# A change to a kernel

A Trainium2 kernel in raw Bass. Each change is traced through the code before it is run; then its result is given, and at the end why.

## The inputs

From the reference program:

~~~python
kernel_name = 'mk_gnn_ffn_d1_gnn_r32_29fac0'
~~~

The reference program's inputs, by name, type and shape:

~~~text
x: float32 [3125, 256]
src: int32 [50000]
dst: int32 [50000]
edge_weight: float32 [50000]
L0_gnn_W: float32 [256, 256]
L0_gnn_b: float32 [256]
L0_ffn_sW1: float32 [256, 256]
L0_ffn_sb1: float32 [256]
L0_ffn_sW2: float32 [256, 128]
L0_ffn_sb2: float32 [128]
L0_ffn_sW3: float32 [128, 256]
L0_ffn_sb3: float32 [256]
L0_ffn_eW1: float32 [4, 256, 128]
L0_ffn_eb1: float32 [4, 128]
L0_ffn_eW2: float32 [4, 128, 64]
L0_ffn_eb2: float32 [4, 64]
L0_ffn_eW3: float32 [4, 64, 256]
L0_ffn_eb3: float32 [4, 256]
L0_ffn_gW: float32 [256, 4]
L0_ffn_gb: float32 [4]
~~~

## The kernel

This version passes the check below.

~~~python
from contextlib import ExitStack
import concourse.bass as bass
from concourse import mybir
P = 128
F32 = mybir.dt.float32
BF16 = mybir.dt.bfloat16
I32 = mybir.dt.int32
ALU = mybir.AluOpType
ACT = mybir.ActivationFunctionType
AX_X = mybir.AxisListType.X
LN_EPS = 1e-5
N_NODES, N_EDGES, D = 3125, 50000, 256
KD = D // P
N_TILES = -(-N_NODES // P)
TAIL = N_NODES - (N_TILES - 1) * P
PAIR = 2 * P
N_PAIRS = N_NODES // PAIR
N_CHUNKS = -(-N_EDGES // P)
TAIL_EDGES = N_EDGES - (N_CHUNKS - 1) * P
STEP = 8
BATCH = 8
PER_PAIR = PAIR // STEP
BATCHES = PER_PAIR // BATCH
COLS = -(-N_CHUNKS // BATCH) * BATCH
MARGIN = 44
WINDOW = STEP + 2 * MARGIN
LAST_CHUNKS = N_CHUNKS - N_PAIRS * PER_PAIR
LOW = -(-MARGIN // STEP)
CARRY = STEP * (max(LOW, LAST_CHUNKS) - 1) + STEP + MARGIN
SUMS = PAIR + CARRY
E = 4
H1 = 6
GEN = 4
assert N_EDGES == N_NODES * P // STEP and COLS % GEN == 0 and SUMS <= 512
assert LOW < LAST_CHUNKS <= BATCH and CARRY >= TAIL
def build(nc, x, ends, ends_tail, wgt, wgt_tail, gnn_wt, gnn_b, sw1, ew1, b1,
          sw2, ew2, b2, sw3, ew3, b3, gate_w, gate_b, out, force_general=False):
    table = nc.dram_tensor("normalised_rows", [N_NODES, D], F32)
    with ExitStack() as ctx:
        def sb(name, shape, dt=F32):
            return ctx.enter_context(nc.sbuf_tensor(name, shape, dt))
        def bank(name):
            return ctx.enter_context(nc.psum_tensor(name, [P, 512], F32))
        def sem(name):
            return ctx.enter_context(nc.semaphore(name))
        x_sb = sb("x_sb", [P, N_TILES, D])
        xn_all = sb("xn_all", [P, N_TILES, D])
        stats0 = sb("stats0", [P, N_TILES, 6])
        mv0 = sb("mv0", [P, N_TILES, 2])
        std0 = sb("std0", [P, N_TILES])
        rstd0 = sb("rstd0", [P, N_TILES])
        row_stats = sb("row_stats", [P, PER_PAIR, 6])
        row_mv = sb("row_mv", [P, PER_PAIR, 2])
        row_std = sb("row_std", [P, PER_PAIR])
        row_rstd = sb("row_rstd", [P, PER_PAIR])
        row_shift = sb("row_shift", [P, PER_PAIR])
        shift0 = sb("shift0", [P, N_TILES])
        eps = sb("eps", [P, 1])
        ends_all = sb("ends_all", [P, COLS, 2], I32)
        src_all, dst_i = ends_all[:, :, 0], ends_all[:, :, 1]
        dst_f = sb("dst_f", [P, COLS])
        rel_all = sb("rel_all", [P, COLS])
        w_all = sb("w_all", [P, COLS])
        starts = sb("starts", [P, COLS])
        away = sb("away", [P, COLS])
        away_max = sb("away_max", [P, 1])
        farthest = sb("farthest", [1, 1])
        flag = sb("flag", [1, 1], I32)
        src_now = sb("src_now", [P, 2, PER_PAIR], I32)
        rel_now = sb("rel_now", [P, 2, PER_PAIR])
        w_now = sb("w_now", [P, 2, PER_PAIR])
        rows = sb("rows", [P, PER_PAIR, D])
        select = sb("select", [P, PER_PAIR, WINDOW])
        ident = sb("ident", [P, P])
        iota = sb("iota", [P, P])
        before = sb("before", [P, E, E])
        owner = sb("owner", [E + 1, 2, P])
        zero_l = sb("zero_l", [1, P], BF16)
        zero_r = sb("zero_r", [1, 512], BF16)
        gnn_wt_sb = sb("gnn_wt_sb", [P, KD, D])
        gnn_b_sb = sb("gnn_b_sb", [P, D])
        sw1_sb = sb("sw1_sb", [P, KD, D])
        ew1_sb = sb("ew1_sb", [P, KD, E, P])
        b1_sb = sb("b1_sb", [P, H1])
        sw2_sb = sb("sw2_sb", [P, KD, P])
        ew2_sb = sb("ew2_sb", [P, E, P])
        b2_sb = sb("b2_sb", [P, 3])
        sw3_sb = sb("sw3_sb", [P, D])
        ew3_sb = sb("ew3_sb", [P, 2, D])
        b3_sb = sb("b3_sb", [E + 1, D])
        gate_w_sb = sb("gate_w_sb", [P, KD, E])
        gate_b_sb = sb("gate_b_sb", [P, E])
        sums = [sb(f"sums{k}", [P, KD, SUMS]) for k in range(2)]
        x1 = sb("x1", [P, 2, D])
        stats = sb("stats", [P, 2, 6])
        mv = sb("mv", [P, 2, 2])
        std = sb("std", [P, 2])
        rstd = sb("rstd", [P, 2])
        xn = sb("xn", [P, 2, D])
        xt = sb("xt", [P, KD, PAIR])
        logit = sb("logit", [P, 2, E])
        top = sb("top", [P, 2])
        low = sb("low", [P, 2, E])
        ex = sb("ex", [P, 2, E])
        total = sb("total", [P, 2])
        inv = sb("inv", [P, 2])
        gate = sb("gate", [P, 2, E])
        gtop = sb("gtop", [P, 2])
        glow = sb("glow", [P, 2, E])
        gex = sb("gex", [P, 2, E])
        ahead = sb("ahead", [P, 2, E, E])
        tied = sb("tied", [P, 2, E, E])
        rank = sb("rank", [P, 2, E])
        kept = sb("kept", [P, 2, E])
        ktotal = sb("ktotal", [P, 2])
        kinv = sb("kinv", [P, 2])
        mix = sb("mix", [P, 2, E + 1])
        mix_t = sb("mix_t", [E + 1, PAIR])
        h1 = sb("h1", [P, H1, PAIR])
        h2 = sb("h2", [P, 3, PAIR])
        y = sb("y", [P, 2, D])
        agg_all = sb("agg_all", [P, KD, N_TILES * P])
        agg_ps = [ctx.enter_context(nc.psum_tensor(f"agg{k}_ps", [P, KD, 512], F32)) for k in range(2)]
        tok_ps = bank("tok_ps")
        mid_ps = bank("mid_ps")
        hid_ps = [bank(f"hid{k}_ps") for k in range(2)]
        experts2_ps, shared2_ps = hid_ps
        gen_select = select[:, :, :].rearrange("p j n -> p (j n)")[:, 0:GEN * P].rearrange(
            "p (j n) -> p j n", j=GEN)
        def by_half(t):
            return t[:, :].rearrange("p (k n) -> p k n", k=2)
        LG = 0
        MT = P
        s_x = [sem(f"s_x{g}") for g in range(7)]
        s_ends = sem("s_ends")
        s_edges = sem("s_edges")
        s_w = sem("s_w")
        s_pad = sem("s_pad")
        s_const = sem("s_const")
        s_stats0 = sem("s_stats0")
        s_var0 = sem("s_var0")
        s_std0 = sem("s_std0")
        s_rstd0 = sem("s_rstd0")
        s_shift0 = sem("s_shift0")
        s_normed = sem("s_normed")
        s_normed_v = sem("s_normed_v")
        s_row_stats = sem("s_row_stats")
        s_row_var = sem("s_row_var")
        s_row_std = sem("s_row_std")
        s_row_rstd = sem("s_row_rstd")
        s_row_shift = sem("s_row_shift")
        s_row_normed = sem("s_row_normed")
        s_edge = sem("s_edge")
        s_resid = sem("s_resid")
        s_table = sem("s_table")
        s_away = sem("s_away")
        s_away_t = sem("s_away_t")
        s_flag = sem("s_flag")
        s_src = sem("s_src")
        s_staged = sem("s_staged")
        s_rows = [sem(f"s_rows{j}") for j in range(PER_PAIR)]
        s_select = [sem(f"s_select{b}") for b in range(BATCHES)]
        s_used = [sem(f"s_used{b}") for b in range(BATCHES)]
        s_summed = sem("s_summed")
        s_copied = sem("s_copied")
        s_combined = sem("s_combined")
        steps_of_pair = (
            "lin x1 stats var std rstd xn turned xt logits h1a h1b h1 l2 h2 mix mix_turned spread mixt mixed end y "
            "logit top low ex total inv gate gtop ahead tied tied_before glow gex order rank kept "
            "ktotal kinv").split()
        s = {n: sem("ffn_" + n) for n in steps_of_pair}
        s_l1 = [sem(f"s_l1_{k}") for k in range(3)]
        s_held = {n: sem(f"s_held_{n}") for n in ("pool", "pe", "dve")}
        s_out = sem("s_out")
        s_gen_rows = [sem(f"s_gen_rows{j}") for j in range(GEN)]
        s_gen_idx = sem("s_gen_idx")
        s_gen_rel = sem("s_gen_rel")
        s_gen_sel = sem("s_gen_sel")
        s_gen_sum = sem("s_gen_sum")
        s_gen_add = sem("s_gen_add")
        groups = [(4 * g, 4) for g in range(6)] + [(N_TILES - 1, 1)]
        N_LOADS = 16
        block = ctx.enter_context(nc.Block())
        def tile_shape(tiles):
            return (2, P, PAIR) if tiles == 2 else (1, TAIL, TAIL)
        @block.sync
        def _(sp):
            sp.dma_start(ends_all[:, 0:N_CHUNKS - 1, :], ends).then_inc(s_ends, 16)
            sp.dma_start(w_all[:, 0:N_CHUNKS - 1], wgt).then_inc(s_edges, 16)
            for g, (t0, n) in enumerate(groups):
                if n == 4:
                    sp.dma_start(x_sb[:, t0:t0 + n, :],
                                 x[t0 * P:(t0 + n) * P, :].rearrange("(t p) d -> p t d", p=P)
                                 ).then_inc(s_x[g], 16)
                else:
                    sp.dma_start(x_sb[0:TAIL, t0, :], x[t0 * P:N_NODES, :]).then_inc(s_x[g], 16)
            for g, (t0, n) in enumerate(groups):
                sp.wait_ge(s_normed, g + 1)
                sp.wait_ge(s_normed_v, min(g + 1, 6))
                if n == 4:
                    sp.dma_start(table[t0 * P:(t0 + n) * P, :].rearrange("(t p) d -> p t d", p=P),
                                 xn_all[:, t0:t0 + n, :]).then_inc(s_table, 16)
                else:
                    sp.dma_start(table[t0 * P:N_NODES, :], xn_all[0:TAIL, t0, :]).then_inc(s_table, 16)
            def load(dst_ap, src_ap):
                sp.dma_start(dst_ap, src_ap).then_inc(s_w, 16)
            sp.wait_ge(s_pad, 6)
            load(gnn_b_sb[:, :], gnn_b.to_broadcast([P, D]))
            load(gnn_wt_sb[:, :, :], gnn_wt.rearrange("(k p) n -> p k n", p=P))
            load(gate_w_sb[:, :, :], gate_w.rearrange("(k p) n -> p k n", p=P))
            load(gate_b_sb[:, :], gate_b.to_broadcast([P, E]))
            load(sw1_sb[:, :, :], sw1.rearrange("(k p) n -> p k n", p=P))
            load(ew1_sb[:, :, :, :], ew1)
            for e in range(E):
                half = 64 * (e % 2)
                load(ew2_sb[:, e, half:half + 64], ew2[e])
            load(b1_sb[:, :], b1)
            load(sw2_sb[:, :, :], sw2.rearrange("(k p) n -> p k n", p=P))
            load(b2_sb[:, :], b2)
            load(sw3_sb[:, :], sw3)
            load(ew3_sb[:, :, :], ew3)
            load(b3_sb[:, :], b3)
            def store(q, tiles):
                sp.wait_ge(s["y"], q + 1)
                if tiles == 2:
                    sp.dma_start(out[bass.ds(q * PAIR, PAIR), :].rearrange("(t p) d -> p t d", p=P),
                                 y[:, :, :]).then_inc(s_out, 16)
                else:
                    sp.dma_start(out[N_PAIRS * PAIR:N_NODES, :], y[0:TAIL, 0, :]).then_inc(s_out, 16)
            with sp.Fori(0, N_PAIRS) as q:
                store(q, 2)
            store(N_PAIRS, 1)
            sp.wait_ge(s_out, 16 * (N_PAIRS + 1))
        @block.gpsimd
        def _(pool):
            pool.iota(starts[:, :], pattern=[[STEP, COLS]], base=-MARGIN, channel_multiplier=0,
                      allow_small_or_imprecise_dtypes=True).then_inc(s_const, 1)
            pool.iota(iota[:, :], pattern=[[1, P]], base=0, channel_multiplier=0,
                      allow_small_or_imprecise_dtypes=True).then_inc(s_const, 1)
            pool.memset(ident[:, :], 0.0).then_inc(s_const, 1)
            pool.memset(before[:, :, :], 1.0).then_inc(s_const, 1)
            pool.memset(owner[:, :, :], 1.0).then_inc(s_const, 1)
            pool.wait_ge(s_const, 5)
            pool.affine_select(out=ident[:, :], in_=ident[:, :], compare_op=ALU.not_equal, fill=1.0,
                               base=0, pattern=[[-1, P]], channel_multiplier=1).then_inc(s_const, 1)
            pool.affine_select(out=before[:, :, :], in_=before[:, :, :], compare_op=ALU.is_gt,
                               fill=0.0, base=0, pattern=[[1, E], [-1, E]],
                               channel_multiplier=0).then_inc(s_const, 1)
            pool.affine_select(out=owner[:, :, :], in_=owner[:, :, :], compare_op=ALU.is_ge,
                               fill=0.0, base=0, pattern=[[P, 2], [1, P]],
                               channel_multiplier=-64).then_inc(s_const, 1)
            pool.wait_ge(s_const, 8)
            pool.affine_select(out=owner[:, :, :], in_=owner[:, :, :], compare_op=ALU.is_ge,
                               fill=0.0, base=63, pattern=[[-P, 2], [-1, P]],
                               channel_multiplier=64).then_inc(s_const, 1)
            pool.wait_ge(s_src, 1)
            for j in range(PER_PAIR):
                pool.indirect_dma_start(
                    rows[:, j, :], None, x[:, :],
                    bass.IndirectOffsetOnAxis(ap=src_now[:, 0, j:j + 1], axis=0)
                ).then_inc(s_rows[j], 16)
            pool.wait_ge(s_table, 16 * len(groups))
            pool.wait_ge(s_flag, 1)
            def gather_pair(i, parity, chunks=PER_PAIR):
                pool.wait_ge(s_staged, i + 1)
                pool.sem_inc(s_held["pool"], 1)
                for j in range(chunks):
                    if j % BATCH == 0:
                        pool.wait_ge(s_used[j // BATCH], i)
                        pool.sem_inc(s_held["pool"], 1)
                    pool.indirect_dma_start(
                        rows[:, j, :], None, table[:, :],
                        bass.IndirectOffsetOnAxis(ap=src_now[:, parity, j:j + 1], axis=0)
                    ).then_inc(s_rows[j], 16)
            with pool.If(pool.value_load(flag[0:1, 0:1], min_val=0, max_val=1)):
                for j in range(GEN):
                    pool.wait_ge(s_rows[j], 16)
                with pool.Fori(0, COLS // GEN) as g:
                    pool.wait_ge(s_gen_idx, g + 1)
                    pool.sem_inc(s_held["pool"], 1)
                    for j in range(GEN):
                        pool.indirect_dma_start(
                            rows[:, j, :], None, table[:, :],
                            bass.IndirectOffsetOnAxis(ap=src_now[:, 0, j:j + 1], axis=0)
                        ).then_inc(s_gen_rows[j], 16)
            with pool.Else():
                gather_pair(1, 1)
                with pool.Fori(2, N_PAIRS, 2) as i:
                    gather_pair(i, 0)
                    gather_pair(i + 1, 1)
                gather_pair(N_PAIRS, 0, LAST_CHUNKS)
        @block.scalar
        def _(act):
            act.wait_ge(s_pad, 2)
            act.dma_start(ends_all[0:TAIL_EDGES, N_CHUNKS - 1:N_CHUNKS, :],
                          ends_tail).then_inc(s_edges, 16)
            act.dma_start(w_all[0:TAIL_EDGES, N_CHUNKS - 1:N_CHUNKS], wgt_tail).then_inc(s_edges, 16)
            act.wait_ge(s_pad, 7)
            for g, (t0, n) in enumerate(groups):
                r = P if n == 4 else TAIL
                act.wait_ge(s_var0, g + 1)
                act.activation(std0[0:r, t0:t0 + n], mv0[0:r, t0:t0 + n, 1], ACT.Sqrt,
                               bias=eps[0:r, :]).then_inc(s_std0, 1)
                act.wait_ge(s_shift0, g + 1)
                for t in range(t0, t0 + min(n, 3)):
                    last = act.activation(xn_all[0:r, t, :], x_sb[0:r, t, :], ACT.Identity,
                                          bias=shift0[0:r, t:t + 1], scale=rstd0[0:r, t:t + 1])
                last.then_inc(s_normed, 1)
            def normalise_rows(b):
                c = slice(b * BATCH, (b + 1) * BATCH)
                act.wait_ge(s_row_var, b + 1)
                act.activation(row_std[:, c], row_mv[:, c, 1], ACT.Sqrt,
                               bias=eps[:, :]).then_inc(s_row_std, 1)
                act.wait_ge(s_row_shift, b + 1)
                for j in range(b * BATCH, (b + 1) * BATCH):
                    last = act.activation(rows[:, j, :], rows[:, j, :], ACT.Identity,
                                          bias=row_shift[:, j:j + 1], scale=row_rstd[:, j:j + 1])
                last.then_inc(s_row_normed, 1)
            def copy_sums(q, parity):
                act.wait_ge(s_summed, q + 1)
                if not (isinstance(q, int) and q == 0):
                    act.wait_ge(s["lin"], q)
                act.activation(sums[parity][:, :, :], agg_ps[parity][:, :, 0:SUMS],
                               ACT.Copy).then_inc(s_copied, 1)
            def ffn(q, tiles):
                T, r, tok = tile_shape(tiles)
                first = isinstance(q, int) and q == 0
                n = q + 1
                act.wait_ge(s["var"], n)
                act.activation(std[0:r, 0:T], mv[0:r, 0:T, 1], ACT.Sqrt,
                               bias=eps[0:r, :]).then_inc(s["std"], 1)
                act.wait_ge(s["turned"], n)
                if not first:
                    act.wait_ge(s_l1[2], q)
                act.activation(xt[:, :, 0:tok], by_half(mid_ps)[:, :, 0:tok],
                               ACT.Copy).then_inc(s["xt"], 1)
                act.wait_ge(s["low"], n)
                act.activation(ex[0:r, 0:T, :], low[0:r, 0:T, :], ACT.Exp).then_inc(s["ex"], 1)
                if not first:
                    act.wait_ge(s["l2"], q)
                def relu1(k):
                    act.wait_ge(s_l1[k], n)
                    for m in (2 * k, 2 * k + 1):
                        last = act.activation(h1[:, m, 0:tok], by_half(hid_ps[k % 2])[:, m % 2, 0:tok],
                                              ACT.Relu, bias=b1_sb[:, m:m + 1])
                    last.then_inc(s[("h1a", "h1b", "h1")[k]], 1)
                relu1(0)
                act.wait_ge(s["glow"], n)
                act.activation(gex[0:r, 0:T, :], glow[0:r, 0:T, :], ACT.Exp).then_inc(s["gex"], 1)
                relu1(1)
                relu1(2)
                act.wait_ge(s["l2"], n)
                if not first:
                    act.wait_ge(s["end"], q)
                act.activation(h2[:, 0, 0:tok], shared2_ps[:, 0:tok], ACT.Relu, bias=b2_sb[:, 0:1])
                for k in range(2):
                    last = act.activation(h2[:, 1 + k, 0:tok], by_half(experts2_ps)[:, k, 0:tok],
                                          ACT.Relu, bias=b2_sb[:, 1 + k:2 + k])
                last.then_inc(s["h2"], 1)
            act.wait_ge(s_flag, 1)
            with act.If(act.value_load(flag[0:1, 0:1], min_val=0, max_val=1)):
                ffn(0, 2)
                with act.Fori(1, N_PAIRS) as q:
                    ffn(q, 2)
                ffn(N_PAIRS, 1)
            with act.Else():
                for b in range(BATCHES):
                    normalise_rows(b)
                copy_sums(0, 0)
                ffn(0, 2)
                with act.Fori(1, N_PAIRS - 1, 2) as q:
                    copy_sums(q, 1)
                    ffn(q, 2)
                    copy_sums(q + 1, 0)
                    ffn(q + 1, 2)
                copy_sums(N_PAIRS - 1, 1)
                ffn(N_PAIRS - 1, 2)
                ffn(N_PAIRS, 1)
        @block.tensor
        def _(pe):
            pe.wait_ge(s_const, 9)
            pe.wait_ge(s_away, 1)
            pe.transpose(mid_ps[0:1, 0:P], away_max[:, :], ident[:, :]).then_inc(s_away_t, 1)
            pe.wait_ge(s_flag, 1)
            pe.wait_ge(s_w, 16 * N_LOADS)
            pe.wait_ge(s_pad, 7)
            def clear(parity):
                for k in range(KD):
                    pe.matmul(agg_ps[parity][:, k, 0:SUMS], zero_l[:, :], zero_r[:, 0:SUMS],
                              start=True, stop=False, skip_group_check=True)
            def add_chunk(j, parity, first_node):
                skip = max(-first_node, 0)
                for k in range(KD):
                    last = pe.matmul(agg_ps[parity][:, k, first_node + skip:first_node + WINDOW],
                                     rows[:, j, k * P:(k + 1) * P], select[:, j, skip:],
                                     start=False, stop=False, skip_group_check=True)
                return last
            def ffn(q, tiles, ready, sums_q):
                T, r, tok = tile_shape(tiles)
                first = isinstance(q, int) and q == 0
                n = q + 1
                def linear():
                    pe.wait_ge(ready[0], ready[1])
                    if not first:
                        pe.wait_ge(s["y"], q)
                    for t in range(T):
                        for k in range(KD):
                            last = pe.matmul(tok_ps[0:r, t * D:(t + 1) * D],
                                             sums_q[:, k, t * P:t * P + r],
                                             gnn_wt_sb[:, k, :], start=(k == 0), stop=(k == KD - 1))
                    last.then_inc(s["lin"], 1)
                def turn():
                    pe.wait_ge(s["xn"], n)
                    if not first:
                        pe.wait_ge(s["mixt"], q)
                    for t in range(T):
                        for k in range(KD):
                            last = pe.transpose(mid_ps[:, k * PAIR + t * P:k * PAIR + t * P + r],
                                                xn[0:r, t, k * P:(k + 1) * P], ident[0:r, 0:r])
                    last.then_inc(s["turned"], 1)
                def logits():
                    pe.wait_ge(s["xt"], n)
                    for t in range(T):
                        for k in range(KD):
                            last = pe.matmul(mid_ps[0:r, LG + t * E:LG + (t + 1) * E],
                                             xt[:, k, t * P:t * P + r], gate_w_sb[:, k, :],
                                             start=(k == 0), stop=(k == KD - 1))
                    last.then_inc(s["logits"], 1)
                def layer1(b):
                    if b == 2:
                        pe.wait_ge(s["h1a"], n)
                    elif not first:
                        pe.wait_ge(s["h2"], q)
                    for m in (2 * b, 2 * b + 1):
                        for k in range(KD):
                            w = sw1_sb[:, k, m * P:(m + 1) * P] if m < 2 else ew1_sb[:, k, m - 2, :]
                            last = pe.matmul(by_half(hid_ps[b % 2])[:, m % 2, 0:tok], w, xt[:, k, 0:tok],
                                             start=(k == 0), stop=(k == KD - 1))
                    last.then_inc(s_l1[b], 1)
                def layer2():
                    pe.wait_ge(s["h1"], n)
                    for k in range(KD):
                        pe.matmul(shared2_ps[:, 0:tok], sw2_sb[:, k, :], h1[:, k, 0:tok],
                                  start=(k == 0), stop=(k == KD - 1))
                    for e in range(E):
                        last = pe.matmul(by_half(experts2_ps)[:, e // 2, 0:tok], ew2_sb[:, e, :],
                                         h1[:, 2 + e, 0:tok], start=(e % 2 == 0), stop=(e % 2 == 1))
                    last.then_inc(s["l2"], 1)
                def turn_gates():
                    pe.wait_ge(s["mix"], n)
                    for t in range(T):
                        last = pe.transpose(mid_ps[0:E + 1, MT + t * P:MT + t * P + r],
                                            mix[0:r, t, :], ident[0:r, 0:r])
                    last.then_inc(s["mix_turned"], 1)
                def spread():
                    pe.wait_ge(s["mixt"], n)
                    pe.wait_ge(s["x1"], n)
                    for k in range(2):
                        last = pe.matmul(by_half(tok_ps)[:, k, 0:tok], owner[:, k, :],
                                         mix_t[:, 0:tok], start=True, stop=True)
                    last.then_inc(s["spread"], 1)
                def layer3():
                    pe.wait_ge(s["mixed"], n)
                    for t in range(T):
                        o = tok_ps[0:r, t * D:(t + 1) * D]
                        c = slice(t * P, t * P + r)
                        pe.matmul(o, h2[:, 0, c], sw3_sb[:, :], start=True, stop=False)
                        for k in range(2):
                            pe.matmul(o, h2[:, 1 + k, c], ew3_sb[:, k, :], start=False, stop=False)
                        last = pe.matmul(o, mix_t[:, c], b3_sb[:, :], start=False, stop=True)
                    last.then_inc(s["end"], 1)
                return {LOW + 4: [linear], 15: [turn], 18: [logits, lambda: layer1(0)],
                        19: [lambda: layer1(1)], 20: [lambda: layer1(2)], 23: [layer2],
                        26: [turn_gates], 28: [spread], 31: [layer3]}
            def run(steps):
                for at in sorted(steps):
                    for step in steps[at]:
                        step()
            def pair(i, parity, chunks=PER_PAIR):
                first = isinstance(i, int) and i == 0
                steps = {}
                if not first:
                    alone = isinstance(i, int) and i == 1
                    steps = ffn(i - 1, 2, (s_copied, 1) if alone else (s_combined, i - 1),
                                sums[1 - parity])
                for j in range(chunks):
                    if j % BATCH == 0:
                        pe.wait_ge(s_select[j // BATCH], i + 1)
                    if not first:
                        pe.wait_ge(s_rows[j], 16 * (i + 1))
                    elif j % BATCH == 0:
                        pe.wait_ge(s_row_normed, j // BATCH + 1)
                    own = first or j >= LOW and chunks == PER_PAIR
                    last = add_chunk(j, parity if own else 1 - parity,
                                     STEP * j - MARGIN + (0 if own else PAIR))
                    if j % BATCH == BATCH - 1:
                        last.then_inc(s_used[j // BATCH], 1)
                    elif j == (LOW if chunks == PER_PAIR else chunks) - 1 and not first:
                        last.then_inc(s_summed, 1)
                    if j == 2 * BATCH and chunks == PER_PAIR:
                        if not first:
                            pe.wait_ge(s_copied, i)
                        clear(1 - parity)
                    for step in steps.pop(j, []):
                        step()
                run(steps)
            with pe.If(pe.value_load(flag[0:1, 0:1], min_val=0, max_val=1)):
                with pe.Fori(0, COLS // GEN) as g:
                    for j in range(GEN):
                        pe.wait_ge(s_gen_rows[j], 16 * (g + 1))
                    pe.sem_inc(s_held["pe"], 1)
                    with pe.Fori(0, N_TILES) as t:
                        step = g * N_TILES + t + 1
                        pe.wait_ge(s_gen_sel, step)
                        for k in range(KD):
                            for j in range(GEN):
                                last = pe.matmul(agg_ps[0][:, k, 0:P],
                                                 rows[:, j, k * P:(k + 1) * P],
                                                 gen_select[:, j, :],
                                                 start=(j == 0), stop=(j == GEN - 1))
                        last.then_inc(s_gen_sum, 1)
                run(ffn(0, 2, (s_combined, 1), sums[0]))
                with pe.Fori(1, N_PAIRS) as q:
                    run(ffn(q, 2, (s_combined, q + 1), sums[0]))
                run(ffn(N_PAIRS, 1, (s_combined, N_PAIRS + 1), sums[0]))
            with pe.Else():
                clear(0)
                pair(0, 0)
                pair(1, 1)
                with pe.Fori(2, N_PAIRS, 2) as i:
                    pair(i, 0)
                    pair(i + 1, 1)
                pair(N_PAIRS, 0, LAST_CHUNKS)
                run(ffn(N_PAIRS, 1, (s_copied, N_PAIRS), sums[1][:, :, PAIR:SUMS]))
        @block.vector
        def _(dve):
            dve.memset(ends_all[:, N_CHUNKS - 1:COLS, :], N_NODES - 1).then_inc(s_pad, 1)
            dve.memset(w_all[:, N_CHUNKS - 1:COLS], 0.0).then_inc(s_pad, 1)
            dve.memset(ew2_sb[:, :, :], 0.0).then_inc(s_pad, 1)
            dve.memset(zero_l[:, :], 0.0).then_inc(s_pad, 1)
            dve.memset(zero_r[:, :], 0.0).then_inc(s_pad, 1)
            dve.memset(mix[:, :, :], 1.0).then_inc(s_pad, 1)
            dve.memset(eps[:, :], LN_EPS).then_inc(s_pad, 1)
            def stage(i, parity, n=PER_PAIR):
                if not (isinstance(i, int) and i < 2):
                    dve.wait_ge(s_used[BATCHES - 1], i - 1)
                c = bass.ds(i * PER_PAIR, n)
                if not (isinstance(i, int) and i == 0):
                    dve.tensor_copy(src_now[:, parity, 0:n], src_all[:, c])
                dve.tensor_copy(rel_now[:, parity, 0:n], rel_all[:, c])
                dve.tensor_copy(w_now[:, parity, 0:n], w_all[:, c]).then_inc(s_staged, 1)
            def selectors(i, b, parity):
                if b == 0:
                    dve.wait_ge(s_staged, i + 1)
                if not (isinstance(i, int) and i == 0):
                    dve.wait_ge(s_used[b], i)
                for j in range(b * BATCH, (b + 1) * BATCH):
                    last = dve.tensor_scalar(select[:, j, :], iota[:, 0:WINDOW],
                                             rel_now[:, parity, j:j + 1], w_now[:, parity, j:j + 1],
                                             ALU.is_equal, ALU.mult)
                last.then_inc(s_select[b], 1)
            dve.wait_ge(s_ends, 16)
            dve.tensor_copy(src_now[:, 0, :], src_all[:, 0:PER_PAIR]).then_inc(s_src, 1)
            def statistics(g):
                t0, n = groups[g]
                r = P if n == 4 else TAIL
                dve.wait_ge(s_x[g], 16)
                for t in range(t0, t0 + n):
                    last = dve.bn_stats(stats0[0:r, t, :], x_sb[0:r, t, :])
                last.then_inc(s_stats0, 1)
                dve.wait_ge(s_stats0, g + 1)
                for t in range(t0, t0 + n):
                    last = dve.bn_aggr(mv0[0:r, t, :], stats0[0:r, t, :])
                last.then_inc(s_var0, 1)
            def reciprocals(g):
                t0, n = groups[g]
                r = P if n == 4 else TAIL
                dve.wait_ge(s_std0, g + 1)
                dve.reciprocal(rstd0[0:r, t0:t0 + n], std0[0:r, t0:t0 + n]).then_inc(s_rstd0, 1)
                dve.wait_ge(s_rstd0, g + 1)
                dve.scalar_tensor_tensor(out=shift0[0:r, t0:t0 + n], in0=mv0[0:r, t0:t0 + n, 0],
                                         scalar=-1.0, in1=rstd0[0:r, t0:t0 + n],
                                         op0=ALU.mult, op1=ALU.mult).then_inc(s_shift0, 1)
                if n == 4:
                    t = t0 + 3
                    dve.tensor_scalar(xn_all[:, t, :], x_sb[:, t, :], mv0[:, t, 0:1],
                                      rstd0[:, t:t + 1], ALU.subtract,
                                      ALU.mult).then_inc(s_normed_v, 1)
            def edge_tables():
                dve.wait_ge(s_edges, 16 * 3)
                dve.wait_ge(s_const, 9)
                dve.tensor_copy(dst_f[:, :], dst_i).then_inc(s_edge, 1)
                dve.wait_ge(s_edge, 1)
                dve.tensor_tensor(rel_all[:, :], dst_f[:, :], starts[:, :], ALU.subtract).then_inc(s_edge, 1)
                dve.wait_ge(s_edge, 2)
                dve.tensor_scalar(away[:, :], rel_all[:, :], (WINDOW - 1) / 2, None,
                                  ALU.subtract).then_inc(s_edge, 1)
                dve.wait_ge(s_edge, 3)
                dve.tensor_reduce(away_max[:, :], away[:, :], AX_X, ALU.max,
                                  apply_absolute_value=True).then_inc(s_away, 1)
                dve.wait_ge(s_away_t, 1)
                dve.tensor_reduce(farthest[:, :], mid_ps[0:1, 0:P], AX_X, ALU.max).then_inc(s_away, 1)
                dve.wait_ge(s_away, 2)
                dve.tensor_scalar(flag[:, :], farthest[:, :], -1.0 if force_general else WINDOW / 2, None,
                                  ALU.is_gt).then_inc(s_flag, 1)
            statistics(0)
            for g in range(1, len(groups)):
                statistics(g)
                reciprocals(g - 1)
                if g == 2:
                    edge_tables()
            reciprocals(len(groups) - 1)
            dve.wait_ge(s_flag, 1)
            def row_statistics(b):
                c = slice(b * BATCH, (b + 1) * BATCH)
                for j in range(b * BATCH, (b + 1) * BATCH):
                    dve.wait_ge(s_rows[j], 16)
                    last = dve.bn_stats(row_stats[:, j, :], rows[:, j, :])
                last.then_inc(s_row_stats, 1)
                dve.wait_ge(s_row_stats, b + 1)
                for j in range(b * BATCH, (b + 1) * BATCH):
                    last = dve.bn_aggr(row_mv[:, j, :], row_stats[:, j, :])
                last.then_inc(s_row_var, 1)
                dve.wait_ge(s_row_std, b + 1)
                dve.reciprocal(row_rstd[:, c], row_std[:, c]).then_inc(s_row_rstd, 1)
                dve.wait_ge(s_row_rstd, b + 1)
                dve.scalar_tensor_tensor(out=row_shift[:, c], in0=row_mv[:, c, 0], scalar=-1.0,
                                         in1=row_rstd[:, c], op0=ALU.mult,
                                         op1=ALU.mult).then_inc(s_row_shift, 1)
            def add_bias(q, tiles):
                if isinstance(q, int) and q == 0:
                    dve.wait_ge(s_w, 16 * N_LOADS)
                    dve.wait_ge(s_normed, len(groups))
                T, r, _ = tile_shape(tiles)
                xq = x_sb[0:r, bass.ds(q * 2, T), :]
                dve.tensor_tensor(xq, xq, gnn_b_sb[0:r, :].unsqueeze(1).to_broadcast([r, T, D]),
                                  ALU.add).then_inc(s_resid, 1)
            def ffn(q, tiles):
                T, r, tok = tile_shape(tiles)
                first = isinstance(q, int) and q == 0
                n = q + 1
                flat = "p t d -> p (t d)"
                def residual():
                    dve.wait_ge(s_resid, n)
                    dve.wait_ge(s["lin"], n)
                    if not first:
                        dve.wait_ge(s["y"], q)
                    dve.tensor_tensor(x1[0:r, 0:T, :], by_half(tok_ps)[0:r, 0:T, :],
                                      x_sb[0:r, bass.ds(q * 2, T), :], ALU.add).then_inc(s["x1"], 1)
                    dve.wait_ge(s["x1"], n)
                    for t in range(T):
                        last = dve.bn_stats(stats[0:r, t, :], x1[0:r, t, :])
                    last.then_inc(s["stats"], 1)
                    dve.wait_ge(s["stats"], n)
                    dve.sem_inc(s_held["dve"], 1)
                    for t in range(T):
                        last = dve.bn_aggr(mv[0:r, t, :], stats[0:r, t, :])
                    last.then_inc(s["var"], 1)
                    dve.wait_ge(s["std"], n)
                    dve.reciprocal(rstd[0:r, 0:T], std[0:r, 0:T]).then_inc(s["rstd"], 1)
                    dve.wait_ge(s["rstd"], n)
                    if not first:
                        dve.wait_ge(s["turned"], q)
                    for t in range(T):
                        last = dve.tensor_scalar(xn[0:r, t, :], x1[0:r, t, :], mv[0:r, t, 0:1],
                                                 rstd[0:r, t:t + 1], ALU.subtract, ALU.mult)
                    last.then_inc(s["xn"], 1)
                def route():
                    R = slice(0, r), slice(0, T)
                    each = [r, T, E]
                    two = [r, T, E, E]
                    def wide(v):
                        return v[R].unsqueeze(2).to_broadcast(each)
                    dve.wait_ge(s["logits"], n)
                    dve.tensor_tensor(logit[R], mid_ps[0:r, LG:LG + T * E].rearrange(
                        "p (t e) -> p t e", e=E), gate_b_sb[0:r, :].unsqueeze(1).to_broadcast(each),
                        ALU.add).then_inc(s["logit"], 1)
                    dve.wait_ge(s["logit"], n)
                    dve.tensor_reduce(top[R], logit[R], AX_X, ALU.max).then_inc(s["top"], 1)
                    dve.wait_ge(s["top"], n)
                    dve.tensor_tensor(low[R], logit[R], wide(top), ALU.subtract).then_inc(s["low"], 1)
                    dve.wait_ge(s["ex"], n)
                    dve.tensor_reduce(total[R], ex[R], AX_X, ALU.add).then_inc(s["total"], 1)
                    dve.wait_ge(s["total"], n)
                    dve.reciprocal(inv[R], total[R]).then_inc(s["inv"], 1)
                    dve.wait_ge(s["inv"], n)
                    dve.tensor_tensor(gate[R], ex[R], wide(inv), ALU.mult).then_inc(s["gate"], 1)
                    dve.wait_ge(s["gate"], n)
                    dve.tensor_reduce(gtop[R], gate[R], AX_X, ALU.max).then_inc(s["gtop"], 1)
                    a = gate[R].unsqueeze(3).to_broadcast(two)
                    b = gate[R].unsqueeze(2).to_broadcast(two)
                    dve.tensor_tensor(ahead[R], b, a, ALU.is_gt).then_inc(s["ahead"], 1)
                    dve.tensor_tensor(tied[R], b, a, ALU.is_equal).then_inc(s["tied"], 1)
                    dve.wait_ge(s["tied"], n)
                    dve.tensor_tensor(glow[R], gate[R], wide(gtop), ALU.subtract).then_inc(s["glow"], 1)
                    dve.tensor_tensor(tied[R], tied[R],
                                      before[0:r, :, :].unsqueeze(1).to_broadcast(two),
                                      ALU.mult).then_inc(s["tied_before"], 1)
                    dve.wait_ge(s["tied_before"], n)
                    dve.tensor_tensor(ahead[R], ahead[R], tied[R], ALU.add).then_inc(s["order"], 1)
                    dve.wait_ge(s["order"], n)
                    dve.tensor_reduce(rank[R], ahead[R], AX_X, ALU.add).then_inc(s["rank"], 1)
                    dve.wait_ge(s["rank"], n)
                    dve.wait_ge(s["gex"], n)
                    dve.scalar_tensor_tensor(out=kept[R], in0=rank[R], scalar=1.5, in1=gex[R],
                                             op0=ALU.is_lt, op1=ALU.mult).then_inc(s["kept"], 1)
                    dve.wait_ge(s["kept"], n)
                    dve.tensor_reduce(ktotal[R], kept[R], AX_X, ALU.add).then_inc(s["ktotal"], 1)
                    dve.wait_ge(s["ktotal"], n)
                    dve.reciprocal(kinv[R], ktotal[R]).then_inc(s["kinv"], 1)
                    dve.wait_ge(s["kinv"], n)
                    if not first:
                        dve.wait_ge(s["mix_turned"], q)
                    dve.tensor_tensor(mix[0:r, 0:T, 0:E], kept[R], wide(kinv),
                                      ALU.mult).then_inc(s["mix"], 1)
                def weigh():
                    dve.wait_ge(s["mix_turned"], n)
                    if not first:
                        dve.wait_ge(s["end"], q)
                    dve.tensor_copy(mix_t[:, 0:tok], mid_ps[0:E + 1, MT:MT + tok]).then_inc(s["mixt"], 1)
                    dve.wait_ge(s["h2"], n)
                    dve.wait_ge(s["spread"], n)
                    dve.tensor_tensor(h2[:, 1:3, 0:tok], h2[:, 1:3, 0:tok],
                                      by_half(tok_ps)[:, :, 0:tok], ALU.mult).then_inc(s["mixed"], 1)
                def finish():
                    dve.wait_ge(s["end"], n)
                    if not first:
                        dve.wait_ge(s_out, 16 * q)
                    dve.tensor_tensor(y[0:r, 0:T, :], by_half(tok_ps)[0:r, 0:T, :], x1[0:r, 0:T, :],
                                      ALU.add).then_inc(s["y"], 1)
                return {"residual": residual, "route": route, "weigh": weigh, "finish": finish}
            def pair(i, parity, next_n=PER_PAIR):
                first = isinstance(i, int) and i == 0
                if first:
                    stage(1, 1)
                    for b in range(1, BATCHES):
                        selectors(0, b, 0)
                        row_statistics(b)
                    selectors(1, 0, 1)
                    selectors(1, 1, 1)
                    add_bias(0, 2)
                    return
                steps = ffn(i - 1, 2)
                stage(i + 1, 1 - parity, next_n)
                selectors(i, 2, parity)
                if not (isinstance(i, int) and i == 1):
                    combine(i - 1, 1 - parity)
                steps["residual"]()
                selectors(i, 3, parity)
                steps["route"]()
                selectors(i + 1, 0, 1 - parity)
                if next_n == PER_PAIR:
                    selectors(i + 1, 1, 1 - parity)
                steps["weigh"]()
                add_bias(i, 2)
                steps["finish"]()
            def combine(q, parity):
                dve.wait_ge(s_copied, q + 1)
                begin = sums[parity][:, :, 0:CARRY]
                dve.tensor_tensor(begin, begin, sums[1 - parity][:, :, PAIR:SUMS],
                                  ALU.add).then_inc(s_combined, 1)
            def run(steps):
                for name in ("residual", "route", "weigh", "finish"):
                    steps[name]()
            def fetch_sums(q, n=PAIR):
                if not (isinstance(q, int) and q == 0):
                    dve.wait_ge(s["lin"], q)
                add_bias(q, 2 if n == PAIR else 1)
                dve.tensor_copy(sums[0][:, :, 0:n],
                                agg_all[:, :, bass.ds(q * PAIR, n)]).then_inc(s_combined, 1)
            with dve.If(dve.value_load(flag[0:1, 0:1], min_val=0, max_val=1)):
                dve.memset(agg_all[:, :, :], 0.0).then_inc(s_gen_add, 1)
                with dve.Fori(0, COLS // GEN) as g:
                    dve.wait_ge(s_gen_add, g * N_TILES + 1)
                    c = bass.ds(g * GEN, GEN)
                    dve.tensor_copy(w_now[:, 0, 0:GEN], w_all[:, c])
                    dve.tensor_copy(rel_now[:, 0, 0:GEN], dst_f[:, c]).then_inc(s_gen_rel, 1)
                    dve.tensor_copy(src_now[:, 0, 0:GEN], src_all[:, c]).then_inc(s_gen_idx, 1)
                    with dve.Fori(0, N_TILES) as t:
                        step = g * N_TILES + t + 1
                        dve.wait_ge(s_gen_rel, g * (N_TILES + 1) + t + 1)
                        dve.wait_ge(s_gen_add, step)
                        for j in range(GEN):
                            last = dve.tensor_scalar(gen_select[:, j, :], iota[:, :],
                                                     rel_now[:, 0, j:j + 1], w_now[:, 0, j:j + 1],
                                                     ALU.is_equal, ALU.mult)
                        last.then_inc(s_gen_sel, 1)
                        dve.wait_ge(s_gen_sel, step)
                        dve.tensor_scalar(rel_now[:, 0, 0:GEN], rel_now[:, 0, 0:GEN], float(P), None,
                                          ALU.subtract).then_inc(s_gen_rel, 1)
                        dve.wait_ge(s_gen_sum, step)
                        so_far = agg_all[:, :, bass.ds(t * P, P)]
                        dve.tensor_tensor(so_far, so_far,
                                          agg_ps[0][:, :, 0:P],
                                          ALU.add).then_inc(s_gen_add, 1)
                dve.wait_ge(s_gen_add, (COLS // GEN) * N_TILES + 1)
                fetch_sums(0)
                run(ffn(0, 2))
                with dve.Fori(1, N_PAIRS) as q:
                    fetch_sums(q)
                    run(ffn(q, 2))
                fetch_sums(N_PAIRS, TAIL)
                run(ffn(N_PAIRS, 1))
            with dve.Else():
                stage(0, 0)
                selectors(0, 0, 0)
                row_statistics(0)
                pair(0, 0)
                pair(1, 1)
                with dve.Fori(2, N_PAIRS - 2, 2) as i:
                    pair(i, 0)
                    pair(i + 1, 1)
                pair(N_PAIRS - 2, 0)
                pair(N_PAIRS - 1, 1, BATCH)
                add_bias(N_PAIRS, 1)
                combine(N_PAIRS - 1, 1)
                run(ffn(N_PAIRS - 1, 2))
                run(ffn(N_PAIRS, 1))
def kernel(x, src, dst, edge_weight, L0_gnn_W, L0_gnn_b, L0_ffn_sW1, L0_ffn_sb1, L0_ffn_sW2,
           L0_ffn_sb2, L0_ffn_sW3, L0_ffn_sb3, L0_ffn_eW1, L0_ffn_eb1, L0_ffn_eW2, L0_ffn_eb2,
           L0_ffn_eW3, L0_ffn_eb3, L0_ffn_gW, L0_ffn_gb):
    import numpy as np
    import concourse.bacc as bacc
    from concourse.bass_utils import run_bass_kernel_spmd
    def chunks(a):
        a = np.asarray(a)
        whole = (N_CHUNKS - 1) * P
        return a[:whole].reshape(N_CHUNKS - 1, P).T, a[whole:].reshape(TAIL_EDGES, 1)
    def row(a):
        return np.asarray(a).reshape(1, -1)
    ew1 = np.asarray(L0_ffn_eW1).reshape(E, KD, P, P).transpose(2, 1, 0, 3)
    ew3 = np.asarray(L0_ffn_eW3).reshape(2, P, D).transpose(1, 0, 2)
    b1 = np.concatenate([np.asarray(L0_ffn_sb1).reshape(2, P), np.asarray(L0_ffn_eb1)]).T
    b2 = np.concatenate([row(L0_ffn_sb2), np.asarray(L0_ffn_eb2).reshape(2, P)]).T
    b3 = np.concatenate([np.asarray(L0_ffn_eb3), row(L0_ffn_sb3)])
    ends = [np.stack(a, axis=2) for a in zip(chunks(src), chunks(dst))]
    laid = [x, *ends, *chunks(edge_weight), np.asarray(L0_gnn_W).T, row(L0_gnn_b),
            L0_ffn_sW1, ew1, b1, L0_ffn_sW2, L0_ffn_eW2, b2, L0_ffn_sW3, ew3, b3, L0_ffn_gW,
            row(L0_ffn_gb)]
    names = ["x", "ends", "ends_tail", "wgt", "wgt_tail", "gnn_wt", "gnn_b", "sw1",
             "ew1", "b1", "sw2", "ew2", "b2", "sw3", "ew3", "b3", "gate_w", "gate_b"]
    nc = bacc.Bacc("TRN2", target_bir_lowering=False, num_devices=1)
    arrays, args = {}, []
    for name, a in zip(names, laid):
        a = np.ascontiguousarray(a)
        arrays[f"in_{name}"] = a
        args.append(nc.dram_tensor(f"in_{name}", a.shape, mybir.dt.from_np(a.dtype),
                                   kind="ExternalInput").ap())
    out = nc.dram_tensor("out", (N_NODES, D), F32, kind="ExternalOutput").ap()
    build(nc, *args, out)
    return run_bass_kernel_spmd(nc, [arrays], core_ids=[0]).results[0]["out"]
~~~

## The check

Each version is built for the chip and then run in the instruction-level simulator with its race detector on. The run must end, and the outputs must be finite and agree with the reference within bounds. A version can fail by a data race, a semaphore race, a deadlock, NaN or inf, wrong values, a read of memory that it has not written, or a refusal by the build. The simulator fills memory that was never written with NaN and refuses most reads of bytes that still belong to an earlier tile.

## Change 1, to the kernel above

~~~diff
--- before.py
+++ after.py
@@ -34,7 +34,7 @@
 assert N_EDGES == N_NODES * P // STEP and COLS % GEN == 0 and SUMS <= 512
 assert LOW < LAST_CHUNKS <= BATCH and CARRY >= TAIL
 def build(nc, x, ends, ends_tail, wgt, wgt_tail, gnn_wt, gnn_b, sw1, ew1, b1,
-          sw2, ew2, b2, sw3, ew3, b3, gate_w, gate_b, out, force_general=False):
+          sw2, ew2, b2, sw3, ew3, b3, gate_w, gate_b, out, force_general=True):
     table = nc.dram_tensor("normalised_rows", [N_NODES, D], F32)
     with ExitStack() as ctx:
         def sb(name, shape, dt=F32):
@@ -281,7 +281,7 @@
                     for j in range(GEN):
                         pool.indirect_dma_start(
                             rows[:, j, :], None, table[:, :],
-                            bass.IndirectOffsetOnAxis(ap=src_now[:, 0, j:j + 1], axis=0)
+                            bass.IndirectOffsetOnAxis(ap=src_now[:, 1, j:j + 1], axis=0)
                         ).then_inc(s_gen_rows[j], 16)
             with pool.Else():
                 gather_pair(1, 1)
@@ -775,7 +775,7 @@
                     c = bass.ds(g * GEN, GEN)
                     dve.tensor_copy(w_now[:, 0, 0:GEN], w_all[:, c])
                     dve.tensor_copy(rel_now[:, 0, 0:GEN], dst_f[:, c]).then_inc(s_gen_rel, 1)
-                    dve.tensor_copy(src_now[:, 0, 0:GEN], src_all[:, c]).then_inc(s_gen_idx, 1)
+                    dve.tensor_copy(src_now[:, 1, 0:GEN], src_all[:, c]).then_inc(s_gen_idx, 1)
                     with dve.Fori(0, N_TILES) as t:
                         step = g * N_TILES + t + 1
                         dve.wait_ge(s_gen_rel, g * (N_TILES + 1) + t + 1)
~~~

### Trace

1. The diff, hunk by hunk.
 - `force_general=True`: `kernel()` calls `build(nc, *args, out)` without the argument, so the flag's threshold becomes -1.0.
 - Pool's general loop takes gather offsets from `src_now[:, 1, j:j + 1]`, j 0..3.
 - The vector loop writes `src_now[:, 1, 0:GEN]`, incrementing `s_gen_idx`. No shape or semaphore changes.

2. Which branch runs? `away_max` is a maximum of absolute values, so `farthest` is at least 0 and `is_gt` -1.0 gives 1. Each of the four engines waits `s_flag` before `value_load`, so all take the `If` side. SP has no branch, and its 13 stores wait only on `s["y"]`. The branches agree.

3. Is slot 1 written under that name before its first read? Trip g=0: the copy of `src_all[:, 0:4]` increments `s_gen_idx` to 1, and Pool waits `g + 1` = 1. Trip 49 waits 50, and trip 97 waits 98, with columns 388..391. Column 391 is padding: index 3124, weight 0, from the `s_pad` memsets. Columns before it come through `s_ends` and `s_edges` 48, both waited by the vector engine. Writer and reader name the same slot.

4. Does slot 0 still matter? The early Pool loop gathers 32 rows of `x` through `src_now[:, 0, j]`, and no vector wait covers those reads. The old copy into slot 0 could therefore meet them in the general branch. `stage`, which writes slots by parity, is only in `Else`. With the new slot nothing overwrites slot 0, so that hazard is gone.

5. Can trip g+1's copy overwrite offsets that gather g still reads? The copy follows `dve.wait_ge(s_gen_add, g * N_TILES + 1)`. For g=1 that is 26: memset plus 25 adds. Each add follows `s_gen_sum`; PE issued those matmuls after `s_gen_rows[j]` reached 16. The DMA page of the Trainium skill says that the full increment means all data landed. Gather 0 is complete, and PE's reads of `rows` too. Closed, likewise for g=97 at 2426.

6. Do early gathers into `rows[:, 0:4]` collide with general gathers? Pool waits `s_rows[j]` 16 for j<4 first. Rows 4..31 may still be landing, but the general branch never reads them. `table` is covered by `s_table` 112.

7. Selector loop. g=0: copy makes `s_gen_rel` 1; t=0 waits 1; the subtraction makes 2; t=24 waits 25 and leaves 26. g=1, t=0 waits 27, which the next copy supplies. g=97, t=24 waits 97*26+25 = 2547, and 2547 is reached by the previous subtraction. Scalar reads of `rel_now` finish under `s_gen_sel` before the in-place subtraction. Is `w_now` covered, having no increment? It is issued before the `rel_now` copy on VectorE, whose queue the PSUM page calls strict FIFO; FIFO alone is not a visibility claim. The DRAIN described by the VectorE page, an intervening `rel_now` copy and `src_now` copy, and the wait on the later increment together leave no adjacent read of it. That is the thinnest place here.

8. PSUM. Step 1: PE waits `s_gen_sel` 1, writes `agg_ps[0][:, k, 0:128]` in two banks with `start` at j=0, and the last matmul increments `s_gen_sum`. The vector engine then reads both banks and increments `s_gen_add`. Step 2's selectors wait `s_gen_add` 2, so PE cannot rewrite the banks early, nor the vector engine the selectors. Last step 2450; `s_gen_add` ends at 2451, exactly the wait after the loop.

9. Handover to the FFN. `fetch_sums(0)` waits all weights and `s_normed` 7 before altering `x_sb`, then `s_combined` becomes 1. PE's linear for q waits q+1 and `s["y"]` q; the next `sums[0]` write waits `s["lin"]` q+1. Tail: columns 3072..3124 lie within 3200; `s_combined` 13 meets PE's wait 13.

10. Deadlock in the sequential FFN? For q=1, the vector engine has finished q=0 and fetches; linear, residual, xn, turned, xt, logits and layer1(0) follow. ACT's `relu1(0)` needs layer1(0), then `glow`; `gex` frees route, mix, turn_gates, spread, mixed, layer3, `y`. `mix_t` waits for `end` q, already met. No cycle.

11. Values. Subtracting 128 per t compares `dst` with each node block; weights multiply matches; 98 groups by 25 tiles cover every edge once. `agg_all` starts at zero. The result is the same aggregation.

12. No certain fault is found. The riskiest new access is the copy into `src_now[:, 1, 0:GEN]` against the previous gather, closed by `dve.wait_ge(s_gen_add, g * N_TILES + 1)`. Residual risk lies in the long general loop and the `w_now` visibility. The forecast is a pass.

Verdict before the run: it passes the check (chance of passing: 85 in 100).

### Result

The version passed the check.

## Why change 1 passed

A near version failed with a data race:

~~~text
RaceCondition: Single-core race (core 0)
WRITE(src_now) without proper synchronization with prior op READ(src_now) that updates s_rows0 to 16, but this WRITE only waited on s_rows0 >= 0.
Prior Instruction I-137 :  PL DMACopy out=[dt.float32@rows_set:[[8192, 128], [1, 256]]] in=[dt.float32@in_x_set:[[256, 3125], [1, 256]], dt.int32@src_now_set:[[64, 128], [1, 1]], R[Pool_last_index_135]] queue=qPoolDynamic mode=Copy oob_is_err=True cce_op=AluOpType.bypass single_packet=False ant_dge_precooked=False  update:S[s_rows0]+=16
[cut]
~~~

From that version to this one:

~~~diff
--- before.py
+++ after.py
@@ -282,5 +282,5 @@
                         pool.indirect_dma_start(
                             rows[:, j, :], None, table[:, :],
-                            bass.IndirectOffsetOnAxis(ap=src_now[:, 0, j:j + 1], axis=0)
+                            bass.IndirectOffsetOnAxis(ap=src_now[:, 1, j:j + 1], axis=0)
                         ).then_inc(s_gen_rows[j], 16)
             with pool.Else():
@@ -776,5 +776,5 @@
                     dve.tensor_copy(w_now[:, 0, 0:GEN], w_all[:, c])
                     dve.tensor_copy(rel_now[:, 0, 0:GEN], dst_f[:, c]).then_inc(s_gen_rel, 1)
-                    dve.tensor_copy(src_now[:, 0, 0:GEN], src_all[:, c]).then_inc(s_gen_idx, 1)
+                    dve.tensor_copy(src_now[:, 1, 0:GEN], src_all[:, c]).then_inc(s_gen_idx, 1)
                     with dve.Fori(0, N_TILES) as t:
                         step = g * N_TILES + t + 1
~~~

With `force_general=True` every engine that branches takes the `If` side, and the weak place is the offsets buffer. Early on, Pool issues 32 indirect gathers of `x`, each reading its offsets from `src_now[:, 0, j:j + 1]` and incrementing `s_rows[j]`. In the general branch Pool waits `s_rows[j]` for j below 4, but the vector engine, which rewrites the offsets, waits for none of them: `row_statistics`, which holds `dve.wait_ge(s_rows[j], 16)`, is called only in `Else`.

In the near version the general copy wrote `src_now[:, 0, 0:GEN]`, the bytes the first four of those gathers may still be reading. The message names this pair: a write of `src_now` against the read by I-137, which updates `s_rows0`, with the write having waited only on `s_rows0 >= 0`.

Here the copy is `dve.tensor_copy(src_now[:, 1, 0:GEN], src_all[:, c])` and the gather reads the same slot 1, so nothing after the early gathers writes slot 0 in this branch. Later trips are held by `dve.wait_ge(s_gen_add, g * N_TILES + 1)`: 26 at g=1, reached only after matmuls that waited all four `s_gen_rows`. The rule, from the message and code: an overwrite of a DMA's offsets must be ordered after that DMA's completion, as by a wait on its semaphore, directly or through another engine that waited on it.

The trace in hindsight. The forecast was right. Step 4 decided it: it found that no vector wait covers the early reads of slot 0 in the general branch and that the new slot removes the conflict; the near version's message confirms that pair. Step 5 closes reuse of slot 1; its 26 and 2426 recount correctly, as do 2547, 2450 and 2451.

Step 4's "32 rows of `x`" is wrong: the loop issues 32 gathers of 128 rows each. Step 3's "Columns before it come through `s_ends` and `s_edges` 48" is wrong for column 390, whose partitions 80 to 127 are memset padding.

Step 7's conclusion on `w_now` holds: the `rel_now` and `src_now` copies stand between the `w_now` copy and its read, and at t=0 the wait on `s_gen_rel` is for the `rel_now` copy, issued after it. The DRAIN that step 7 also counts adds nothing, since it is no visibility fence. The pass settles that doubt for the checker only; on a chip it is not run.

To carry over. When a forced branch reuses a DMA's offset buffer, check that the engine writing it waits, directly or through another engine, on the semaphores of earlier gathers reading those bytes, or that it writes a different slot and the reader follows.
